# A change to a kernel

A Trainium2 kernel in Tile. Each change is traced through the code before it is run; then its result is given, and at the end why.

## The inputs

From the reference program:

~~~python
kernel_name = 'mk_conv_attn_hybrid_d2_conv_nchw256_99c4c0'
~~~

The reference program's inputs, by name, type and shape:

~~~text
x: float32 [2, 256, 48, 48]
L0_conv_Wq: float32 [256, 256]
L0_conv_bq: float32 [256]
L0_conv_Wk: float32 [256, 256]
L0_conv_bk: float32 [256]
L0_conv_Wv: float32 [256, 256]
L0_conv_bv: float32 [256]
L0_conv_Wp: float32 [64, 2]
L0_conv_bp: float32 [64]
L0_conv_Wfc: float32 [2304, 256]
L0_conv_w1: float32 [256, 1, 3, 3]
L0_conv_w2: float32 [256, 1, 3, 3]
L0_conv_rate1: float32 []
L0_conv_rate2: float32 []
L1_attn_W_in: float32 [1160, 256]
L1_attn_conv_w: float32 [640, 4]
L1_attn_conv_b: float32 [640]
L1_attn_dt_bias: float32 [8]
L1_attn_A_log: float32 [8]
L1_attn_Dp: float32 [8]
L1_attn_gnorm_w: float32 [512]
L1_attn_norm_w: float32 [256]
L1_attn_W_out: float32 [256, 512]
L1_ffn_Wg: float32 [256, 8]
L1_ffn_bg: float32 [8]
L1_ffn_W1: float32 [8, 256, 1024]
L1_ffn_b1: float32 [8, 1024]
L1_ffn_W2: float32 [8, 1024, 256]
L1_ffn_b2: float32 [8, 256]
~~~

## The kernel

This version passes the check below. Parts that the changes do not touch are left out, as marked.

~~~python
from contextlib import ExitStack
import numpy as np
import concourse.bass as bass
import concourse.tile as tile
from concourse import mybir
from concourse._compat import with_exitstack
F32 = mybir.dt.float32
I32 = mybir.dt.int32
AF = mybir.ActivationFunctionType
ALU = mybir.AluOpType
AX = mybir.AxisListType
P = 128
B, C, H, W = 2, 256, 48, 48
N = H * W
NH = C // P
HD = 64
PAD = 3
QR, QC = 8, 16
NRB, NCB = H // QR, W // QC
NKEY = (QR + 2 * PAD) * (QC + 2 * PAD)
NEG = -3.0e38
DI, DS, SH = 512, 64, 8
NK = DI // P
CONV = DI + 2 * DS
NM = CONV // P
TB = QR * W
NJ = TB // P
NBLK = N // TB
E, HID = 8, 1024
NHC = HID // P
# ... lines 31 to 34 left out
RW = C + 4
BIG = 2 * P
KBIG, KSML = NT // BIG, NT // P
EARLY = -((-2 * N + E * (BIG - 1)) // BIG)
NBIG = -((-2 * NT + E * (BIG - 1)) // BIG)
# ... lines 40 to 49 stand in the diff
    for _use in _uses.split():
        BANKS[_use] = _uses.split()[0], _n
def _columns(*parts):
    d, n = {}, 0
    for name, k in parts:
# ... lines 55 to 57 left out
_VEC, NVEC = _columns(
    ("bq", NH), ("bk", NH), ("bv", NH), ("bp", 1), ("wp", 2), ("w1", NH * 9), ("w2", NH * 9), ("norm_w", NH),
    ("gnorm_w", NK), ("conv_w", NM * 4), ("conv_b", NM), ("Dp", NK),
)
_ROW, NROW = _columns(("dt_bias", SH), ("A_log", SH), ("bg", E), ("rate1", 1), ("rate2", 1))
_CST, NCST = _columns(
    ("ident", P), ("le", P), ("lt", P), ("group", P), ("lin", W), ("rank", E), ("tri", E * E), ("base", E),
    ("eid", E), ("kbig", E * KBIG), ("ksml", E * KSML), ("iota", NBIG), ("tok", NJ),
)
def bcast(ap, axis, shape):
# ... lines 68 to 100 stand in the diff
        self.ctx, self.tc, self.nc = ctx, tc, tc.nc
        self.ins, self.out = ins, out
    def pool(self, name, bufs, ctx=None, **kw):
        return (ctx or self.ctx).enter_context(self.tc.tile_pool(name=name, bufs=bufs, **kw))
    def bank(self, use):
        tag, n = BANKS[use]
        return self.ps.tile([P, 512], F32, tag=tag, name=tag, bufs=n)
    def setup(self):
        nc, ins = self.nc, self.ins
        self.ps = self.pool("ps", 1, space=bass.MemoryType.PSUM)
# ... lines 111 to 114 left out
        nc.sync.dma_start(cst, ins["cst"])
        vec = const.tile([P, NVEC], F32, name="vec")
        nc.sync.dma_start(vec, ins["vec"])
        row = const.tile([P, NROW], F32, name="row")
        nc.sync.dma_start(row, ins["row"].to_broadcast([P, NROW]))
        self.c = {k: cst[:, a:b] for k, (a, b) in _CST.items()}
        self.v = {k: vec[:, a:b] for k, (a, b) in _VEC.items()}
        self.r = {k: row[:, a:b] for k, (a, b) in _ROW.items()}
# ... lines 123 to 126 left out
        nc.vector.memset(self.ones, 1.0)
    def rsqrt(self, out, in_, eps, scale=1.0):
        nc = self.nc
        k = in_.shape[-1]
# ... lines 131 to 139 stand in the diff
            k = piece.shape[0]
            self.nc.tensor.transpose(ps[: piece.shape[-1], n : n + k], piece, self.ident[:k, :k])
            n += k
    def layer0_setup(self, ctx):
        nc, ins, v, r = self.nc, self.ins, self.v, self.r
        wts = self.pool("l0w", 1, ctx)
        w = {}
        for k in ("Wq", "Wk", "Wv"):
            w[k] = wts.tile([P, NH, C], F32, name=k)
            nc.sync.dma_start(w[k], ins[k].rearrange("(h p) o -> p h o", p=P))
        new = lambda name, shape: wts.tile(shape, F32, name=name)
        bq8, bkp, rbv = (new(k, [P, NH]) for k in ("bq8", "bkp", "rbv"))
# ... lines 152 to 154 left out
        w2r = new("w2r", [P, NH * 9])
        nc.vector.tensor_scalar(w2r, v["w2"], r["rate2"], None, ALU.mult)
        pec, per = new("pec", [P, W]), new("per", [P, H])
        nc.vector.tensor_scalar(pec, self.c["lin"], v["wp"][:, 0:1], None, ALU.mult)
        nc.vector.tensor_scalar(per, self.c["lin"], v["wp"][:, 1:2], None, ALU.mult)
        if PE_TAPS:
            diag = new("diag", [P, NH, PE_TAPS, P])
            for h in range(NH):
                for i, k in enumerate(TAPS[:PE_TAPS]):
                    nc.gpsimd.tensor_scalar(diag[:, h, i, :], self.ident, v["w1"][:, 9 * h + k : 9 * h + k + 1], None, ALU.mult)
            w["diag"] = diag
        self.l0 = dict(w, bq8=bq8, bkp=bkp, rbv=rbv, w2r=w2r, pec=pec, per=per)
# ... lines 167 to 172 stand in the diff
        for h in range(NH):
            x = xn[:, h, :]
            nc.sync.dma_start(x, self.ins["x"][b, h * P : (h + 1) * P, :])
            st = self.small.tile([P, 6, 6], F32, tag="gst", name="gst", bufs=2)
            for i in range(6):
                nc.vector.bn_stats(st[:, i, :], x[:, i * 384 : (i + 1) * 384])
            mv = self.small.tile([P, 2], F32, tag="gmv", name="gmv")
            nc.vector.bn_aggr(mv, st)
            ps = self.bank("keys")
            nc.tensor.matmul(ps[:, 0:1], lhsT=self.c["group"], rhs=mv[:, 0:1], start=True, stop=True)
            mean = self.small.tile([P, 1], F32, tag="gmean", name="gmean")
            nc.vector.tensor_copy(mean, ps[:, 0:1])
            d = self.small.tile([P, 1], F32, tag="gd", name="gd")
            nc.vector.tensor_sub(d, mv[:, 0:1], mean)
            vd = self.small.tile([P, 1], F32, tag="gvd", name="gvd")
            nc.vector.scalar_tensor_tensor(vd, d, d, mv[:, 1:2], ALU.mult, ALU.add)
            ps = self.bank("keys")
            nc.tensor.matmul(ps[:, 0:1], lhsT=self.c["group"], rhs=vd, start=True, stop=True)
            rstd = self.small.tile([P, 1], F32, tag="grstd", name="grstd")
            self.rsqrt(rstd, ps[:, 0:1], 1e-5)
            nc.vector.tensor_scalar(x, x, mean, rstd, ALU.subtract, ALU.mult)
            yield
        self.xn = xn
# ... lines 196 to 210 stand in the diff
        cols = slice(rb * TB, (rb + 1) * TB)
        val = self.att.tile([P, NJ, C], F32, tag="v", name="v", bufs=1)
        for j in range(NJ):
            ps = self.bank("keys")
            tok = slice(rb * TB + j * P, rb * TB + (j + 1) * P)
            self.project(ps[:, :C], lambda k: xn[:, k, tok], lambda k: l0["Wv"][:, k, :])
            nc.scalar.copy(val[:, j, :], ps[:, :C])
        nc.sync.dma_start(self.values[b][cols, :].rearrange("(j p) c -> p j c", p=P), val)
# ... lines 219 to 236 stand in the diff
        cols = slice(rb * TB, (rb + 1) * TB)
        for h in range(NH):
            ps = self.bank("keys")
            self.project(ps[:, :TB], lambda k: l0["Wq"][:, k, h * P : (h + 1) * P], lambda k: xn[:, k, cols])
            nc.scalar.activation(
                q[:, h].rearrange("p b (r c) -> p r b c", r=QR), ps[:, :TB].rearrange("p (r b c) -> p r b c", r=QR, b=NCB),
# ... lines 243 to 251 stand in the diff
            if PE_TAPS:
# ... lines 253 to 262 stand in the diff
                src, dst = grid(xn[:, h, :], H)[:, ri, ci], own[:, ro, co]
                w = self.v["w1"][:, 9 * h + k : 9 * h + k + 1]
                if i == 0 and PE_TAPS:
# ... lines 266 to 270 left out
                if i % 2 == 0:
                    yield
            nc.scalar.activation(own, own, AF.Relu)
# ... lines 274 to 279 stand in the diff
                x = grid(row["res"][:, h, :], QR)[:, ro, co]
                self.nc.vector.scalar_tensor_tensor(
                    x, row["hid"][:, h, ri.start - rb * QR + 1 : ri.stop - rb * QR + 1, ci], self.l0["w2r"][:, 9 * h + k : 9 * h + k + 1], x,
# ... lines 283 to 307 stand in the diff
                ps = self.bank("att")
                nc.tensor.matmul(
                    ps[:, :nkey], lhsT=row["q"][rows, h, cb, :],
                    rhs=key[rows, h, r0 - rb * QR + PAD : r1 - rb * QR + PAD, c0:c1], start=True, stop=True,
                )
                nc.vector.tensor_tensor_reduce(
                    prob[:, j, :nkey], ps[:, :nkey], mask[:, :nkey], 1.0, NEG, ALU.add, ALU.max, top[:, j : j + 1]
# ... lines 315 to 317 left out
            for j in range(2):
                nc.scalar.activation(
                    prob[:, j, :nkey], prob[:, j, :nkey], AF.Exp, bias=ntop[:, j : j + 1], accum_out=den[:, j : j + 1]
# ... lines 321 to 323 left out
            for j in range(2):
                nc.scalar.activation(prob[:, j, :nkey], prob[:, j, :nkey], AF.Copy, scale=rden[:, j : j + 1])
            yield
            pt = att.tile([P, 2, 3, P], F32, tag="pt", name="pt")
            for j in range(2):
                ps = self.bank("att")
                for i, (k0, nk) in enumerate(chunks):
                    nc.tensor.transpose(ps[:nk, i * P : (i + 1) * P], prob[:, j, k0 : k0 + nk], self.ident)
                nc.scalar.copy(pt[:step, j, : nch - 1, :].rearrange("p i q -> p (i q)"), ps[:step, : (nch - 1) * P])
                nc.scalar.copy(pt[:last, j, nch - 1, :], ps[:last, (nch - 1) * P : nch * P])
            yield
            po = self.bank("av")
            for i, (k0, nk) in enumerate(chunks):
                for j in range(2):
                    a = 2 * h + j
                    nc.tensor.matmul(
                        po[j * HD : (j + 1) * HD, :P], lhsT=val[:nk, i, a * HD : (a + 1) * HD], rhs=pt[:nk, j, i, :],
                        start=i == 0, stop=i == nch - 1,
                    )
            x = grid(row["res"][:, h, :], QR)[:, :, cb * QC : (cb + 1) * QC]
# ... lines 344 to 360 stand in the diff
                if 0 <= rb - 1 < NRB:
                    streams.append(self.layer0_queries(rb - 1, rows[b]))
                if rb == NRB and b + 1 < B:
                    streams[-1] = chain(streams[-1], self.group_norm(b + 1))
                if 0 <= rb < NRB:
# ... lines 366 to 373 stand in the diff
        new = lambda name, shape: wts.tile(shape, F32, name=name)
        win = new("win", [P, NH, DI + CONV])
        nc.sync.dma_start(win, ins["W_in"][:, : DI + CONV].rearrange("(h p) o -> p h o", p=P))
        wdg = new("wdg", [P, NH, SH + E])
        nc.sync.dma_start(wdg[:, :, :SH], ins["W_in"][:, DI + CONV :].rearrange("(h p) o -> p h o", p=P))
        nc.sync.dma_start(wdg[:, :, SH:], ins["Wg"].rearrange("(h p) o -> p h o", p=P))
        wout = new("wout", [P, NK, C + E])
        nc.sync.dma_start(wout[:, :, :C], ins["W_out"].rearrange("(h p) o -> p h o", p=P))
# ... lines 382 to 384 left out
        dph = new("dph", [P, NK])
        nc.vector.tensor_scalar(dph, v["Dp"], 0.5, None, ALU.mult)
        with ExitStack() as tmp:
            wo = self.pool("wo", 1, tmp).tile([P, NH, DI], F32, name="wo")
            nc.sync.dma_start(wo, ins["W_outT"].rearrange("(h p) o -> p h o", p=P))
            ps = self.bank("front")
            for k in range(NK):
                self.project(
                    ps[:, k * E : (k + 1) * E], lambda h: wo[:, h, k * P : (k + 1) * P], lambda h: wdg[:, h, SH:]
                )
            self.project(ps[:, NK * E : (NK + 1) * E], lambda h: self.ones, lambda h: wdg[:, h, SH:])
            nc.vector.tensor_copy(wout[:, :, C:], ps[:, : NK * E].rearrange("p (k e) -> p k e", k=NK))
            sg = new("sg", [P, E])
            nc.vector.tensor_copy(sg, ps[:, NK * E : (NK + 1) * E])
        for k in range(NH):
            for w in (win[:, k, :], wdg[:, k, :SH]):
                nc.gpsimd.tensor_scalar(w, w, v["norm_w"][:, k : k + 1], None, ALU.mult)
        for k in range(NK):
            w = wout[:, k, :]
            nc.gpsimd.tensor_scalar(w, w, v["gnorm_w"][:, k : k + 1], None, ALU.mult)
        states = [new(f"state{i}", [P, NK, P]) for i in range(2)]
        for s in states:
            nc.gpsimd.memset(s, 0.0)
# ... lines 408 to 413 stand in the diff
        tiny = lambda name, n=NJ: small.tile([P, n], F32, tag=name, name=name)
        x = self.res.tile([P, NH, TB], F32, tag="x", name="x", bufs=1)
        nc.sync.dma_start(x, self.x[b][blk])
        t = m.tile([P, NJ, C], F32, tag="t", name="t", bufs=1)
        st = small.tile([P, NJ, 6], F32, tag="lst", name="lst")
        mv = small.tile([P, NJ, 2], F32, tag="lmv", name="lmv")
        for j in range(NJ):
            ps = self.bank("front")
            self.transposes(ps, [x[:, h, j * P : (j + 1) * P] for h in range(NH)])
            nc.scalar.copy(t[:, j, :], ps[:, :C])
# ... lines 424 to 437 left out
        tr = m.tile([P, NJ, C], F32, tag="tr", name="tr", bufs=3)
# ... lines 439 to 445 left out
        xnt = m.tile([P, NH, 3 + TB], F32, tag="xnt", name="xnt", bufs=3)
        if blk == 0:
            nc.gpsimd.memset(xnt[:, :, 0:3], 0.0)
        else:
            nc.gpsimd.tensor_copy(xnt[:, :, 0:3], self.xnt[b][:, :, TB:])
        self.xnt[b] = xnt
        for k in range(NH):
            ps = self.bank("front")
            self.transposes(ps, [t[:, j, k * P : (k + 1) * P] for j in range(NJ)])
            nc.scalar.copy(xnt[:, k, 3:], ps[:, :TB])
        yield
        pd = self.bank("front")
        for j in range(NJ):
            cols = slice(3 + j * P, 3 + (j + 1) * P)
            self.project(pd[:, j * 16 : (j + 1) * 16], lambda k: xnt[:, k, cols], lambda k: wdg[:, k, :])
# ... lines 461 to 464 left out
        ga = small.tile([P, NJ, E], F32, tag="ga", name="ga", bufs=3)
# ... lines 466 to 470 left out
        ps = self.bank("front")
# ... lines 472 to 474 left out
        nc.scalar.copy(flat(sums), ps[:, : NJ * SH])
        nc.vector.tensor_scalar(flat(a), ps[:, : NJ * SH], -1.0, None, ALU.mult)
        ps = self.bank("front")
        nc.tensor.transpose(ps[: NJ * SH, :P], flat(a), self.ident)
        cum = small.tile([NJ * SH, P], F32, tag="cum", name="cum")
        nc.vector.tensor_copy(cum, ps[: NJ * SH, :P])
        g = b * NBLK + blk
# ... lines 482 to 487 stand in the diff
        wc = self.v["conv_w"]
        cc = m.tile([P, TB], F32, tag="cc", name="cc")
        for i in (NM - 1, *range(NM - 1)):
            ps = self.bank("xbc")
            self.project(ps[:, : 3 + TB], lambda k: win[:, k, DI + i * P : DI + (i + 1) * P], lambda k: xnt[:, k, :])
            nc.scalar.activation(
                xc[:, i, :], ps[:, 3 : 3 + TB], AF.Identity, bias=self.v["conv_b"][:, i : i + 1],
                scale=wc[:, 4 * i + 3 : 4 * i + 4],
            )
            for k in range(3):
# ... lines 498 to 504 stand in the diff
            if i == NM - 1:
                for k in range(2):
                    nc.sync.dma_start(cc[k * DS : (k + 1) * DS, :], xc[DS:P, NM - 1, :])
        rows = m.tile([P, NJ, RW], F32, tag="rows", name="rows")
        gl = small.tile([P, NJ, E], F32, tag="gl", name="gl", bufs=3)
        block.update(
            xc=xc, cc=cc, gl=gl, rows=rows, mv2=small.tile([P, NJ, 2], F32, tag="mv2", name="mv2"),
            rs2=small.tile([P, NJ], F32, tag="rs2", name="rs2"),
        )
        yield
    def softplus(self, x):
# ... lines 516 to 522 left out
        nc.vector.tensor_sub(c, e, c)
        nc.vector.reciprocal(e, w)
        nc.vector.tensor_mul(c, c, e)
# ... lines 526 to 531 stand in the diff
        n = blk * NJ + j
        cols = slice(j * P, (j + 1) * P)
        hp = lambda ap: ap.rearrange("p (s q) -> p s q", s=SH)
        kq = lambda ap: ap.rearrange("p (k q) -> p k q", k=NK)
        row = m.tile([P, SH, P], F32, tag="row", name="row")
        nc.sync.dma_start(
# ... lines 538 to 544 stand in the diff
        end = small.tile([P, NK], F32, tag="end", name="end")
        nc.gpsimd.tensor_copy(end, ec[:, :, P - 1])
        mt = row
        for s in range(SH):
            nc.scalar.activation(mt[:, s, :], row[:, s, :], AF.Relu, bias=sums[:, j, s : s + 1])
        nc.scalar.activation(mt, mt, AF.Exp, scale=-1.0)
# ... lines 551 to 564 stand in the diff
        nc.vector.tensor_tensor(mt, mt, bcast(gm, 1, [P, SH, P]), ALU.mult)
        if n > 0:
            m2 = ec
            nc.gpsimd.tensor_tensor(m2, bcast(cc[:, cols], 1, [P, NK, P]), ec, ALU.mult)
        yield
        ps = self.bank("scan")
        for k in range(NK):
            self.project(
# ... lines 573 to 575 left out
        z = m.tile([P, DI], F32, tag="z", name="z")
        nc.scalar.activation(z, ps, AF.Tanh, scale=0.5)
# ... lines 578 to 580 left out
        pst = self.bank("scan")
        for k in range(2):
            nc.tensor.matmul(
                pst[k * DS : (k + 1) * DS, :C], lhsT=btt, rhs=hp(xw)[:, k::2, :], start=True, stop=True
            )
        new = self.state[b] = m.tile([P, NK, DS], F32, tag="state", name="state")
# ... lines 587 to 589 left out
        else:
            nc.vector.tensor_tensor(new, old, bcast(end, 2, [P, NK, DS]), ALU.mult)
            nc.vector.tensor_add(new, pst, new)
        for k in range(2):
            rows = slice(k * DS, (k + 1) * DS)
            nc.scalar.activation(l1["states"][n % 2][rows, :, rows], new[rows], AF.Copy, scale=0.5)
        py = self.bank("py")
        for s in range(SH):
            nc.tensor.matmul(
                py[s % 2 * HD : (s % 2 + 1) * HD, s // 2 * P : (s // 2 + 1) * P],
                lhsT=xd[:, s * HD : (s + 1) * HD], rhs=mt[:, s, :], start=s < 2, stop=n == 0 and s >= SH - 2,
            )
        yield
        if n > 0:
            for k in range(NK):
                nc.tensor.matmul(
                    py[:, k * P : (k + 1) * P], lhsT=l1["states"][(n - 1) % 2][:, k, :], rhs=m2[:, k, :],
                    start=False, stop=k == NK - 1,
                )
        y = m.tile([P, DI], F32, tag="y", name="y")
        for k in range(NK):
            nc.vector.scalar_tensor_tensor(
                kq(y)[:, k], xc[:, k, cols], l1["dph"][:, k : k + 1], kq(py)[:, k], ALU.mult, ALU.add
# ... lines 613 to 616 left out
    def mamba_tail(self, j, block):
        nc, l1, small, m = self.nc, self.l1, self.small, self.m
        y, g = block["y", j], block["g"]
        sq = m.tile([P, DI], F32, tag="z", name="sq")
        nc.scalar.activation(sq, y, AF.Square)
        nc.gpsimd.tensor_add(sq[:, :C], sq[:, :C], sq[:, C:])
        nc.gpsimd.tensor_add(sq[:, :P], sq[:, :P], sq[:, P:C])
        yield
        ps = self.bank("tail")
        for k in range(NK):
            nc.tensor.matmul(
                ps[:, : C + E], lhsT=y[:, k * P : (k + 1) * P], rhs=l1["wout"][:, k, :], start=k == 0, stop=k == NK - 1
            )
        nc.tensor.matmul(ps[:, C + E : C + E + 1], lhsT=sq[:, :P], rhs=self.ones[:, 0:1], start=True, stop=True)
        rg = small.tile([P, 1], F32, tag="rg", name="rg")
        self.rsqrt(rg, ps[:, C + E : C + E + 1], 1e-5, 1.0 / DI)
        h = block["tr"][:, j, :]
        nc.vector.scalar_tensor_tensor(h, ps[:, :C], rg, h, ALU.mult, ALU.add)
        nc.vector.scalar_tensor_tensor(
            block["gl"][:, j, :], ps[:, C : C + E], rg, block["ga"][:, j, :], ALU.mult, ALU.add
        )
        yield
        t0 = g * TB + j * P
        put = nc.sync.dma_start(self.out[t0 : t0 + P, :], h)
        self.alone(put, "sums", "no tile adds to these tokens yet")
        self.firsts.append(put.ins)
        st = small.tile([P, 6], F32, tag="lst2", name="lst2")
        mv, rs = block["mv2"][:, j, :], block["rs2"][:, j : j + 1]
        nc.vector.bn_stats(st, h)
        nc.vector.bn_aggr(mv, st)
        self.rsqrt(rs, mv[:, 1:2], 1e-5)
        nc.vector.tensor_scalar(block["rows"][:, j, :C], h, mv[:, 0:1], rs, ALU.subtract, ALU.mult)
        if j == NJ - 1:
            yield
            shape = [P, NJ, E]
            dm = small.tile([P, NJ], F32, tag="dm", name="dm")
            nc.vector.tensor_sub(dm, block["mean"][:, :, 0], block["mv2"][:, :, 0])
            lg = small.tile(shape, F32, tag="lg", name="lg")
            nc.vector.tensor_tensor(lg, bcast(dm, 2, shape), bcast(l1["sg"], 1, shape), ALU.mult)
            nc.vector.tensor_add(lg, lg, block["gl"])
            nc.vector.tensor_tensor(lg, lg, bcast(block["rs2"], 2, shape), ALU.mult)
            nc.vector.tensor_tensor(lg, lg, bcast(self.r["bg"], 1, shape), ALU.add)
# ... lines 659 to 684 stand in the diff
        rank = bcast(self.c["rank"], 1, shape)
        def first_max(name, x):
            top = small.tile([P, NJ], F32, tag=f"top{name}", name="top")
# ... lines 688 to 696 left out
        rest = small.tile(shape, F32, tag="rest", name="rest")
        nc.vector.scalar_tensor_tensor(rest, oh1, NEG, lg, ALU.mult, ALU.add)
        top2, oh2, _ = first_max("2", rest)
        both = small.tile(shape, F32, tag="both", name="both")
        nc.vector.tensor_add(both, oh1, oh2)
        ps = self.bank("tail")
# ... lines 703 to 705 left out
        before = small.tile([P, NJ + 1, E], F32, tag="before", name="before")
        nc.vector.tensor_copy(before[:, 0, :], self.base)
        for j in range(NJ):
            nc.vector.tensor_add(before[:, j + 1, :], before[:, j, :], ps[:, (NJ + j) * E : (NJ + j + 1) * E])
        self.base = before[:, NJ, :]
        place = small.tile(shape, F32, tag="place", name="place")
        nc.vector.tensor_tensor(
            place, before[:, :NJ, :], ps[:, 0 : NJ * E].rearrange("p (j e) -> p j e", j=NJ), ALU.add
        )
        slot = small.tile([P, 2, NJ], F32, tag="slot", name="slot")
        for i, oh in enumerate((oh1, oh2)):
            nc.vector.tensor_tensor(oh, oh, place, ALU.mult)
            nc.vector.tensor_reduce(slot[:, i, :], oh, AX.X, ALU.add)
        index = small.tile([P, 2, NJ], I32, tag="index", name="index")
        nc.vector.tensor_copy(index, slot)
# ... lines 721 to 726 left out
        nc.vector.tensor_copy(rows[:, :, C], s)
        nc.vector.tensor_mul(rows[:, :, C + 1], e, s)
        nc.vector.tensor_copy(rows[:, :, C + 2], pick1)
        nc.vector.tensor_scalar(rows[:, :, C + 3], self.c["tok"], float(g * TB), None, ALU.add)
        for j in range(NJ):
            for i in range(2):
                put = nc.gpsimd.indirect_dma_start(
                    self.xs, bass.IndirectOffsetOnAxis(ap=index[:, i, j : j + 1], axis=0), rows[:, j, :], None
                )
                self.alone(put, "rows", "no two rows go to one place, and none to one that is being read")
                self.puts.append(put.ins)
    def experts_setup(self):
        nc = self.nc
        self.xs = self.dram.tile([PADR + P, RW], F32, name="xs")
        put = nc.sync.dma_start(self.xs[PADR : PADR + P, :], self.ins["pad"])
        self.alone(put, "rows", "apart from all other rows")
        self.pads = [put.ins]
        put = nc.sync.dma_start(self.out[NT : NT + P, :], self.ins["pad"][:, :C])
        self.alone(put, "sums", "apart from all tokens")
        self.base = self.c["base"]
        self.puts, self.firsts, self.last = [], [put.ins], None
        self.used = self.const.tile([P, E], F32, name="used")
        nc.vector.memset(self.used, 0.0)
    def alone(self, put, group, reason):
        self.tc.declare_no_dep(put.ins, group=group, reason=reason)
        self.tc.add_to_no_dep_group(group, put.ins)
    def after(self, put, group, members, reason):
        for i in members:
            self.tc.add_manual_dep(
                put.ins, i.name, mybir.DependencyInfo(mybir.DependencyClass.Sync, mybir.DependencyReason.DATA),
                reason=reason,
            )
        self.tc.declare_no_dep(put.ins, group=group, keep=members, reason=reason)
        self.tc.add_to_no_dep_group(group, put.ins)
    def tables(self, ctx, big, sml):
# ... lines 762 to 772 left out
        def before(name, n):
# ... lines 774 to 778 left out
        def tiles(name, n, rows, start, m, spare):
# ... lines 780 to 794 left out
            first = new(name + "first", [P, m])
# ... lines 796 to 799 left out
            step = new(name + "step", [P, m])
# ... lines 801 to 819 left out
        if sml:
            rest, start = new("rest", [P, E]), new("start2", [P, E])
# ... lines 822 to 839 left out
    def experts(self, items):
        nc, ins = self.nc, self.ins
        sp, wp, hp = nc.sync, self.ew, self.eh
        def load(table, i, nb):
# ... lines 844 to 852 left out
            self.after(get, "rows", waits, "the rows, put there without an order")
            with self.tc.issue_after(get.ins):
                v = sp.value_load(reg[0:1, 1, i : i + 1], min_val=0, max_val=(E - 1) * P)
                self.last = sp.dma_start(w, ins["We"][bass.ds(v, P), :]).ins
            return w, xg, rank[:, i : i + 1], nb
        def run(w, xg, rank, nb):
            n = nb * P
            w1 = w[:, : NH * HID].rearrange("p (k o) -> p k o", k=NH)
            w2 = w[:, NH * HID : NH * HID + NHC * C].rearrange("p (k o) -> p k o", k=NHC)
            b1 = w[:, NH * HID + NHC * C : NH * HID + NHC * C + NHC]
            b2 = w[:, EW - C :]
            xt = hp.tile([P, NH, BIG], F32, tag="xt", name="xt")
            ps = self.bank("att")
            for k in range(NH):
# ... lines 867 to 870 left out
            nc.vector.tensor_copy(xt[:, :, :n], ps[:, : NH * n].rearrange("p (k q) -> p k q", k=NH))
# ... lines 872 to 879 left out
            hid = hp.tile([P, NHC, BIG], F32, tag="hid", name="hid")
            for c in range(NHC):
                ps = self.bank("att")
                for k in range(NH):
                    nc.tensor.matmul(
                        ps[:, :n], lhsT=w1[:, k, c * P : (c + 1) * P], rhs=xt[:, k, :n],
                        start=k == 0, stop=k == NH - 1,
                    )
                nc.scalar.activation(hid[:, c, :n], ps[:, :n], AF.Gelu, bias=b1[:, c : c + 1])
# ... lines 889 to 891 left out
            for i in range(nb):
                po = self.bank("po")[:, :C]
                for c in range(NHC):
                    nc.tensor.matmul(
                        po, lhsT=hid[:, c, i * P : (i + 1) * P], rhs=w2[:, c, :], start=c == 0, stop=c == NHC - 1
                    )
                y = hp.tile([P, C], F32, tag="y", name="y", bufs=4)
# ... lines 899 to 903 left out
                self.after(put, "sums", waits, "the tokens themselves, and the sums of the tile before")
                self.firsts.append(put.ins)
                yield
        before = iter(())
        for i, item in enumerate(items):
            t = run(*load(*item))
            for _ in range(4):
                next(t)
                yield
            yield from before
            yield i
            before = t
        yield from before
    def run(self):
        self.setup()
        self.mamba_setup()
        self.experts_setup()
        self.x = [self.dram.tile([NBLK, P, NH, TB], F32, name=f"x{b}") for b in range(B)]
        self.res = self.pool("res", 4)
        with ExitStack() as l1:
            self.m = self.pool("m", 2, l1)
            mambas = [self.mamba_steps(b) for b in range(B)]
# ... lines 926 to 951 stand in the diff
            big, sml = self.tables(ffn, NBIG - EARLY, NSML)
            self.fill(ffn)
            n, order = NBIG - EARLY, []
# ... lines 955 to 961 stand in the diff
def _masks():
    def often(i, n, size, block):
        lo, hi = max(0, i * block - PAD), min(size, (i + 1) * block + PAD)
        m = np.zeros((block, hi - lo), np.float64)
        for q in range(block):
            for d in range(-PAD, PAD + 1):
# ... lines 968 to 971 left out
    out = np.zeros((9, P, NKEY), np.float32)
    for a, rb in enumerate((0, 1, NRB - 1)):
        for b, cb in enumerate((0, 1, NCB - 1)):
            r, c = often(rb, NRB, H, QR), often(cb, NCB, W, QC)
# ... lines 976 to 979 left out
def _constants():
# ... lines 981 to 983 left out
    parts = {
# ... lines 985 to 991 left out
    cst = np.concatenate([np.asarray(parts[k], np.float32) for k in _CST], axis=1)
    pad = np.zeros((P, RW), np.float32)
    pad[:, C + 3] = NT + i
    return {"cst": cst, "amask": _masks(), "pad": pad}
def _arrays(i):
    i = {k: np.asarray(a) for k, a in i.items()}
    l0 = lambda k: i["L0_conv_" + k]
    at = lambda k: i["L1_attn_" + k]
    ff = lambda k: i["L1_ffn_" + k]
    cols = lambda a: a.reshape(-1, P).T
    taps = lambda a, k: a.reshape(-1, P, k).transpose(1, 0, 2).reshape(P, -1)
    vec = {
        "bq": cols(l0("bq")), "bk": cols(l0("bk")), "bv": cols(l0("bv")), "bp": cols(np.tile(l0("bp"), 2)),
        "wp": np.tile(l0("Wp"), (2, 1)), "w1": taps(l0("w1"), 9), "w2": taps(l0("w2"), 9),
        "norm_w": cols(at("norm_w")), "gnorm_w": cols(at("gnorm_w")), "conv_w": taps(at("conv_w"), 4),
        "conv_b": cols(at("conv_b")), "Dp": cols(np.repeat(at("Dp"), HD)),
    }
    row = {
        "dt_bias": at("dt_bias"), "A_log": at("A_log"), "bg": ff("bg"),
        "rate1": l0("rate1").reshape(1), "rate2": l0("rate2").reshape(1),
    }
    byp = lambda a, k: a.reshape(E, k, P, -1).transpose(0, 2, 1, 3).reshape(E, P, -1)
    experts = np.concatenate(
        [byp(ff("W1"), NH), byp(ff("W2"), NHC), byp(ff("b1"), NHC), np.tile(ff("b2")[:, None, :], (1, P, 1))], axis=2
    )
    out = {
        "x": i["x"].reshape(B, C, N),
        "Wq": l0("Wq").T, "Wk": l0("Wk").T, "Wv": l0("Wv").T,
        "W_in": at("W_in").T, "W_out": at("W_out").T, "W_outT": at("W_out"),
        "Wg": ff("Wg"), "We": experts.reshape(E * P, EW),
        "vec": np.concatenate([vec[k] for k in _VEC], axis=1),
        "row": np.concatenate([row[k] for k in _ROW])[None, :],
# ... lines 1024 to 1026 left out
def kernel(**inputs):
# ... lines 1028 to 1031 left out
    ins = {
# ... lines 1033 to 1041 left out
~~~

## The check

Each version is built for the chip and then run in the instruction-level simulator with its race detector on. The run must end, and the outputs must be finite and agree with the reference within bounds. A version can fail by a data race, a semaphore race, a deadlock, NaN or inf, wrong values, a read of memory that it has not written, or a refusal by the build. The simulator fills memory that was never written with NaN and refuses most reads of bytes that still belong to an earlier tile. Tile gives a tile its slot at its first write; tiles of one tag take their slots in the order in which the code first writes them, while other ready work may be reordered; a deadlock over slots is found when the kernel is built.

## Change 1, to the kernel above

~~~diff
--- before.py
+++ after.py
@@ -40,10 +40,12 @@
 NSML = (2 * NT + E * (P - 1)) // P - 2 * NBIG
 EW = NH * HID + NHC * C + NHC + C
 TAPS = (4, 0, 3, 6, 2, 5, 8, 1, 7)
+NSTT = 6
 PE_TAPS = 3
 RESERVE = 3
 LEAD = 3
-AHEAD = 300, 0, 0, 0, 0
+SLOTS = NBLK + 2
+EARLY1 = 2
 LAST = NRB + 1
 BANKS = {}
 for _n, _uses in ((2,"keys att"),(1,"po av conv"),(1,"front"),(1,"xbc"),(1,"scan"),(1,"py"),(1,"tail")):
@@ -68,33 +70,38 @@
     return ap.unsqueeze(axis).to_broadcast(shape)
 def grid(ap, r):
     return ap.rearrange("p (r c) -> p r c", r=r)
-def together(*streams):
-    streams = list(streams)
-    while streams:
-        for s in list(streams):
-            if next(s, StopIteration) is StopIteration:
-                streams.remove(s)
-        yield
-def chain(*streams):
-    for s in streams:
-        yield from s
-def part(stream):
-    for s in stream:
-        yield
-        if s is not None:
-            return
-def ahead(tc, stream, by):
-    while True:
-        tc.cur_priority -= by
-        try:
-            mark = next(stream)
-        except StopIteration:
-            return
-        finally:
-            tc.cur_priority += by
-        yield mark
-def drain(stream):
-    for _ in stream:
+class Steps:
+    def __init__(self, stream, n):
+        self.stream, self.n = iter(stream), n
+    def __iter__(self):
+        return self.stream
+def chain(*parts):
+    def steps():
+        for part in parts:
+            yield from part
+    return Steps(steps(), sum(part.n for part in parts))
+def merge(*parts):
+    def steps():
+        left = [[0, i, part] for i, part in enumerate(parts)]
+        while left:
+            p = min(left, key=lambda p: ((p[0] + 0.5) / max(p[2].n, 1), p[1]))
+            if next(p[2].stream, StopIteration) is StopIteration:
+                left.remove(p)
+            else:
+                p[0] += 1
+                yield
+    return Steps(steps(), sum(part.n for part in parts))
+def counted(n):
+    return lambda f: lambda *args: Steps(f(*args), n)
+def take(part, n):
+    def steps():
+        for _ in range(n):
+            if next(part.stream, StopIteration) is StopIteration:
+                return
+            yield
+    return Steps(steps(), n)
+def drain(part):
+    for _ in part:
         pass
 class Kernel:
     def __init__(self, ctx, tc, ins, out):
@@ -131,9 +138,17 @@
         t = self.small.tile([P, k], F32, tag=f"rs{k}", name="rs")
         nc.vector.tensor_scalar(t, in_, scale, eps, ALU.mult, ALU.add)
         nc.gpsimd.tensor_tensor(out, t, self.half[:, :k], ALU.pow)
-    def project(self, ps, lhs, rhs):
+    def project(self, ps, lhs, rhs, first=None):
         for k in range(NH):
-            self.nc.tensor.matmul(ps, lhsT=lhs(k), rhs=rhs(k), start=k == 0, stop=k == NH - 1)
+            i = self.nc.tensor.matmul(ps, lhsT=lhs(k), rhs=rhs(k), start=k == 0, stop=k == NH - 1)
+            if k == 0:
+                self.follow(i, first)
+    def follow(self, inst, first):
+        if first is not None:
+            self.tc.add_manual_dep(
+                inst.ins, first.ins.name, mybir.DependencyInfo(mybir.DependencyClass.Sync, mybir.DependencyReason.DATA),
+                reason="the tile that the results go to",
+            )
     def transposes(self, ps, pieces):
         n = 0
         for piece in pieces:
@@ -167,6 +182,7 @@
         self.values = [self.dram.tile([N, C], F32, name=f"values{b}") for b in range(B)]
         self.img = self.pool("img", 1, ctx)
         self.att = self.pool("att", 2, ctx)
+    @counted(NH)
     def group_norm(self, b):
         nc = self.nc
         xn = self.img.tile([P, NH, N], F32, tag="xn", name="xn")
@@ -196,15 +212,17 @@
     def ring(self, rows, name, rb, pad):
         tile_ = rows[rb][name] = self.img.tile([P, NH, QR + 2 * pad, W], F32, tag=name, name=name, bufs=3)
         above = rows[rb - 1][name] if rb > 0 else None
+        first = None
         if above is not None:
-            self.nc.scalar.copy(tile_[:, :, 0:pad, :], above[:, :, QR : QR + pad, :])
-        return tile_, above
+            first = self.nc.scalar.copy(tile_[:, :, 0:pad, :], above[:, :, QR : QR + pad, :])
+        return tile_, above, first
     def taps(self, rb, order=TAPS):
         for k in order:
             di, dj = k // 3 - 1, k % 3 - 1
             r0, r1 = max(rb * QR, -di), min((rb + 1) * QR, H - di)
             c0, c1 = max(0, -dj), min(W, W - dj)
             yield k, slice(r0 + di, r1 + di), slice(c0 + dj, c1 + dj), slice(r0 - rb * QR, r1 - rb * QR), slice(c0, c1)
+    @counted(2)
     def layer0_keys(self, b, rb, rows):
         nc, l0 = self.nc, self.l0
         xn = self.xn
@@ -219,18 +237,19 @@
         yield
         pe = self.att.tile([P, QR, W], F32, tag="pe", name="pe", bufs=1)
         shape = [P, QR, W]
-        key, above = self.ring(rows, "key", rb, PAD)
+        key, above, first = self.ring(rows, "key", rb, PAD)
         nc.gpsimd.tensor_tensor(
             pe, bcast(l0["pec"], 1, shape), bcast(l0["per"][:, rb * QR : (rb + 1) * QR], 2, shape), ALU.add
         )
         for h in range(NH):
             ps = self.bank("keys")
-            self.project(ps[:, :TB], lambda k: l0["Wk"][:, k, h * P : (h + 1) * P], lambda k: xn[:, k, cols])
+            self.project(ps[:, :TB], lambda k: l0["Wk"][:, k, h * P : (h + 1) * P], lambda k: xn[:, k, cols], first)
             own = key[:, h, PAD : PAD + QR, :]
             nc.vector.scalar_tensor_tensor(own, grid(ps[:, :TB], QR), l0["bkp"][:, h : h + 1], pe, ALU.add, ALU.add)
         if above is not None:
             nc.scalar.copy(above[:, :, PAD + QR :, :], key[:, :, PAD : 2 * PAD, :])
         yield
+    @counted(NH)
     def layer0_queries(self, rb, rows):
         nc, l0, xn = self.nc, self.l0, self.xn
         q = rows[rb]["q"] = self.att.tile([P, NH, NCB, P], F32, tag="q", name="q")
@@ -243,9 +262,10 @@
                 AF.Identity, bias=l0["bq8"][:, h : h + 1], scale=HD ** -0.5,
             )
             yield
+    @counted(2 * (NSTT // 2) + 1)
     def layer0_conv1(self, rb, rows):
         nc, xn = self.nc, self.xn
-        hid, above = self.ring(rows, "hid", rb, 1)
+        hid, above, first = self.ring(rows, "hid", rb, 1)
         for h in range(NH):
             own = hid[:, h, 1 : 1 + QR, :]
             base = None
@@ -253,10 +273,12 @@
                 ps = self.bank("conv")
                 base = grid(ps[:, :TB], QR)
                 for i, (k, ri, ci, ro, co) in enumerate(self.taps(rb, TAPS[:PE_TAPS])):
-                    nc.tensor.matmul(
+                    mm = nc.tensor.matmul(
                         base[:, ro, co], lhsT=self.l0["diag"][:, h, i, :], rhs=grid(xn[:, h, :], H)[:, ri, ci],
                         start=i == 0, stop=i == PE_TAPS - 1,
                     )
+                    if i == 0:
+                        self.follow(mm, first)
             side = (1, 7) if rb else (7, 1)
             rest = [k for k in TAPS[PE_TAPS:] if k not in side]
             for i, (k, ri, ci, ro, co) in enumerate(self.taps(rb, (*side, *rest) if PE_TAPS else TAPS)):
@@ -274,6 +296,7 @@
         if above is not None:
             nc.scalar.copy(above[:, :, 1 + QR :, :], hid[:, :, 1:2, :])
         yield
+    @counted(9)
     def layer0_conv2(self, b, rb, row):
         for k, ri, ci, ro, co in self.taps(rb):
             for h in range(NH):
@@ -283,25 +306,28 @@
                     ALU.mult, ALU.add,
                 )
             yield
-        self.nc.sync.dma_start(self.x[b][rb], row["res"])
-    def attend(self, b, rb, cb, row):
+    @counted(4)
+    def attend(self, b, rb, cb, row, h):
         nc, l0, att, key = self.nc, self.l0, self.att, row["key"]
         r0, r1 = max(0, rb * QR - PAD), min(H, (rb + 1) * QR + PAD)
         c0, c1 = max(0, cb * QC - PAD), min(W, (cb + 1) * QC + PAD)
         nc_, nkey = c1 - c0, (r1 - r0) * (c1 - c0)
         step = P // nc_ * nc_
         chunks = [(i, min(step, nkey - i)) for i in range(0, nkey, step)]
-        mask = att.tile([P, NKEY], F32, tag="mask", name="mask")
-        kind = lambda i, n: 0 if i == 0 else 2 if i == n - 1 else 1
-        nc.sync.dma_start(mask[:, :nkey], self.ins["amask"][kind(rb, NRB) * 3 + kind(cb, NCB), :, :nkey])
-        val = att.tile([P, 3, C], F32, tag="val", name="val")
-        values = self.values[b].rearrange("(r c) o -> r c o", r=H)
-        for i, (k0, nk) in enumerate(chunks):
-            a = r0 + k0 // nc_
-            nc.sync.dma_start(val[:nk, i, :], values[a : a + nk // nc_, c0:c1, :])
+        if h == 0:
+            mask = att.tile([P, NKEY], F32, tag="mask", name="mask")
+            kind = lambda i, n: 0 if i == 0 else 2 if i == n - 1 else 1
+            nc.sync.dma_start(mask[:, :nkey], self.ins["amask"][kind(rb, NRB) * 3 + kind(cb, NCB), :, :nkey])
+            val = att.tile([P, 3, C], F32, tag="val", name="val")
+            values = self.values[b].rearrange("(r c) o -> r c o", r=H)
+            for i, (k0, nk) in enumerate(chunks):
+                a = r0 + k0 // nc_
+                nc.sync.dma_start(val[:nk, i, :], values[a : a + nk // nc_, c0:c1, :])
+            row["mask", cb], row["val", cb] = mask, val
+        mask, val = row["mask", cb], row["val", cb]
         nch, last = len(chunks), chunks[-1][1]
-        for h in range(NH):
-            prob = att.tile([P, 2, NKEY], F32, tag="prob", name="prob", bufs=3)
+        if 1:
+            prob = att.tile([P, 2, NKEY], F32, tag="prob", name="prob", bufs=2)
             top, ntop, den, rden = (self.small.tile([P, 2], F32, tag=k, name=k) for k in ("top", "ntop", "den", "rden"))
             for j in range(2):
                 rows = slice(j * HD, (j + 1) * HD)
@@ -344,17 +370,27 @@
             nc.vector.scalar_tensor_tensor(x, grid(po[:, :P], QR), l0["rbv"][:, h : h + 1], x, ALU.add, ALU.add)
             yield
     def layer0_values(self, b, rb, row):
-        res = row["res"] = self.res.tile([P, NH, TB], F32, tag="res", name="res", bufs=3)
-        cols = slice(rb * TB, (rb + 1) * TB)
-        self.nc.sync.dma_start(res, self.ins["x"][b, :, cols].rearrange("(h p) n -> p h n", p=P))
-        yield from together(
-            self.attend(b, rb, 1, row), chain(self.attend(b, rb, 0, row), self.attend(b, rb, 2, row))
+        def start():
+            res = row["res"] = self.res.tile([P, NH, TB], F32, tag="res", name="res", bufs=3)
+            cols = slice(rb * TB, (rb + 1) * TB)
+            self.nc.sync.dma_start(res, self.ins["x"][b, :, cols].rearrange("(h p) n -> p h n", p=P))
+            yield
+        def end():
+            self.nc.sync.dma_start(self.x[b][rb], row["res"])
+            yield
+        att = lambda cb, h: self.attend(b, rb, cb, row, h)
+        before, self.rest = self.rest, chain(att(2, 1), Steps(end(), 1))
+        return chain(
+            Steps(start(), 1), merge(
+                self.layer0_conv2(b, rb, row),
+                chain(merge(before, att(0, 0)), merge(att(0, 1), att(1, 0)), merge(att(1, 1), att(2, 0))),
+            )
         )
-        yield from self.layer0_conv2(b, rb, row)
     def layer0_steps(self):
         rows = [[{} for _ in range(NRB)] for _ in range(B)]
-        yield from self.group_norm(0)
-        for step in range(LAST + NRB + 2):
+        out = []
+        self.rest = Steps((), 0)
+        for step in range(LAST + NRB + 3):
             streams = []
             for b in range(B):
                 rb = step - b * LAST
@@ -366,8 +402,12 @@
                     streams.append(chain(self.layer0_keys(b, rb, rows[b]), self.layer0_conv1(rb, rows[b])))
                 if 0 <= rb - 2 < NRB:
                     streams.append(self.layer0_values(b, rb - 2, rows[b][rb - 2]))
-            yield from together(*streams)
-            yield step
+                if rb - 2 == NRB:
+                    streams.append(self.rest)
+                    self.rest = Steps((), 0)
+            out.append(merge(*streams))
+        out[0] = chain(self.group_norm(0), out[0])
+        return out
     def mamba_setup(self):
         nc, ins, r, v = self.nc, self.ins, self.r, self.v
         wts = self.pool("l1w", 1)
@@ -408,6 +448,7 @@
         self.l1 = dict(win=win, wdg=wdg, wout=wout, na=na, dph=dph, sg=sg, states=states)
         self.cum = self.dram.tile([B * NBLK, NJ * SH, P], F32, name="cum")
         self.state, self.xnt = {}, {}
+    @counted(4)
     def mamba_norm(self, b, blk, block):
         nc, l1, small, m = self.nc, self.l1, self.small, self.m
         wdg = l1["wdg"]
@@ -482,6 +523,7 @@
         nc.sync.dma_start(self.cum[g], cum)
         block.update(g=g, xnt=xnt, dt=dt, sums=sums, ga=ga, tr=tr, mean=mv)
         yield
+    @counted(NM + 1)
     def mamba_conv(self, block):
         nc, small, m, win, xnt = self.nc, self.small, self.m, self.l1["win"], block["xnt"]
         xc = m.tile([P, NM, TB], F32, tag="xc", name="xc")
@@ -498,7 +540,7 @@
                 nc.vector.scalar_tensor_tensor(
                     xc[:, i, :], ps[:, k : k + TB], wc[:, 4 * i + k : 4 * i + k + 1], xc[:, i, :], ALU.mult, ALU.add
                 )
-            th = m.tile([P, TB], F32, tag="th", name="th", bufs=1)
+            th = m.tile([P, TB], F32, tag="th", name="th", bufs=2)
             nc.scalar.activation(th, xc[:, i, :], AF.Tanh, scale=0.5)
             nc.vector.scalar_tensor_tensor(xc[:, i, :], th, 1.0, xc[:, i, :], ALU.add, ALU.mult)
             yield
@@ -526,6 +568,7 @@
         nc.scalar.activation(w, w, AF.Ln)
         nc.vector.tensor_add(w, w, c)
         nc.vector.scalar_tensor_tensor(x, x, 0.0, w, ALU.max, ALU.add)
+    @counted(5)
     def scan_chunk(self, b, blk, j, block):
         nc, small, l1, m = self.nc, self.small, self.l1, self.m
         xnt, xc, cc, sums = (block[k] for k in ("xnt", "xc", "cc", "sums"))
@@ -538,7 +581,7 @@
             row.rearrange("p s t -> p (s t)"),
             self.cum[block["g"], j * SH : (j + 1) * SH, :].rearrange("s t -> (s t)").unsqueeze(0).to_broadcast([P, SH * P]),
         )
-        ec = m.tile([P, NK, P], F32, tag="ec", name="ec")
+        ec = m.tile([P, NK, P], F32, tag="ec", name="ec", bufs=1)
         for k in range(2):
             rows = slice(k * DS, (k + 1) * DS)
             nc.scalar.activation(ec[rows], row[rows, k::2, :], AF.Exp, scale=-1.0)
@@ -551,14 +594,14 @@
         pg = self.bank("scan")
         nc.tensor.matmul(pg[:, 0:P], lhsT=xc[0:DS, NM - 1, cols], rhs=cc[0:DS, cols], start=True, stop=True)
         nc.tensor.transpose(pg[:, P : P + DS], xc[0:DS, NM - 1, cols], self.ident[:DS, :DS])
-        gm = m.tile([P, P], F32, tag="gm", name="gm")
+        gm = m.tile([P, P], F32, tag="gm", name="gm", bufs=1)
         nc.vector.scalar_tensor_tensor(gm, pg[:, 0:P], 0.25, self.c["le"], ALU.mult, ALU.mult)
-        btt = m.tile([P, DS], F32, tag="btt", name="btt")
+        btt = m.tile([P, DS], F32, tag="btt", name="btt", bufs=1)
         nc.scalar.activation(btt, pg[:, P : P + DS], AF.Copy, scale=0.5)
         yield
         ps = self.bank("scan")
         self.transposes(ps, [xc[:, k, cols] for k in range(NK)])
-        xd = m.tile([P, DI], F32, tag="xd", name="xd")
+        xd = m.tile([P, DI], F32, tag="xd", name="xd", bufs=1)
         nc.vector.tensor_tensor(hp(xd), hp(ps), bcast(block["dt"][:, j, :], 2, [P, SH, HD]), ALU.mult)
         xw = m.tile([P, DI], F32, tag="xw", name="xw", bufs=1)
         nc.gpsimd.tensor_tensor(hp(xw), hp(xd), mt[:, :, P - 1 : P].to_broadcast([P, SH, HD]), ALU.mult)
@@ -659,26 +702,22 @@
             self.gate(g, lg, block["rows"])
         yield
     def mamba_steps(self, b):
-        blocks, tail = [{} for _ in range(NBLK)], iter(())
+        blocks, tail, out = [{} for _ in range(NBLK)], Steps((), 0), []
         for step in range(NBLK + 2):
-            def scan(blk, tail):
-                for j in range(NJ):
-                    yield from together(ahead(self.tc, self.scan_chunk(b, blk, j, blocks[blk]), AHEAD[0]), ahead(self.tc, tail, AHEAD[1]))
-                    tail = self.mamba_tail(j, blocks[blk])
-                self.tail = tail
             streams = []
             if step >= 2:
-                streams.append(scan(step - 2, tail))
+                scans = []
+                for j in range(NJ):
+                    scans.append(merge(self.scan_chunk(b, step - 2, j, blocks[step - 2]), tail))
+                    tail = Steps(self.mamba_tail(j, blocks[step - 2]), 3 + (j == NJ - 1))
+                streams.append(chain(*scans))
             if 1 <= step <= NBLK:
-                streams.append(ahead(self.tc, self.mamba_conv(blocks[step - 1]), AHEAD[2]))
+                streams.append(self.mamba_conv(blocks[step - 1]))
             if step < NBLK:
-                streams.append(ahead(self.tc, self.mamba_norm(b, step, blocks[step]), AHEAD[3]))
-            yield from together(*streams)
-            if step >= 2:
-                tail = self.tail
-            if step == NBLK + 1:
-                yield from tail
-            yield step
+                streams.append(self.mamba_norm(b, step, blocks[step]))
+            out.append(merge(*streams))
+        out.append(tail)
+        return out
     def gate(self, g, lg, rows):
         nc, small = self.nc, self.small
         shape = [P, NJ, E]
@@ -926,26 +965,20 @@
             with ExitStack() as l0:
                 self.layer0_setup(l0)
                 steps = self.layer0_steps()
-                lead, slots = LEAD, NBLK + 2
-                for _ in range(lead):
-                    drain(part(steps))
-                total, done = LAST + NRB + 2 - lead, 0
-                for slot in range(slots):
-                    n = -((slot + 1) * -total // slots) - done
-                    done += n
-                    streams = [part(mambas[0])]
-                    if n:
-                        streams.append(chain(*[part(steps) for _ in range(n)]))
-                    if slot >= slots - 2:
-                        streams.append(part(mambas[1]))
-                    drain(together(*streams))
+                drain(chain(*steps[:LEAD]))
+                rest = steps[LEAD:]
+                cut = lambda i: len(rest) * i // SLOTS
+                for i in range(SLOTS):
+                    streams = [mambas[0][i], chain(*rest[cut(i) : cut(i + 1)])]
+                    if i >= SLOTS - EARLY1:
+                        streams.append(mambas[1][i - SLOTS + EARLY1])
+                    drain(merge(*streams))
             with ExitStack() as ffn:
+                drain(mambas[0][-1])
                 self.experts_pools(ffn, 2)
                 table, = self.tables(ffn, EARLY, 0)
-                tiles = ahead(self.tc, self.experts([(table, i, 2) for i in range(EARLY)]), AHEAD[4])
-                for blk in range(NBLK):
-                    n = (blk + 1) * (EARLY - RESERVE) // NBLK - blk * (EARLY - RESERVE) // NBLK
-                    drain(together(part(mambas[1]), chain(*[part(tiles) for _ in range(n)])))
+                tiles = Steps(self.experts([(table, i, 2) for i in range(EARLY)]), EARLY * 7)
+                drain(merge(take(tiles, 7 * (EARLY - RESERVE)), chain(*mambas[1][EARLY1:])))
                 drain(tiles)
         with ExitStack() as ffn:
             self.experts_pools(ffn, 3)
@@ -955,7 +988,7 @@
             for i in range(n):
                 order.append((big, i, 2))
                 order += [(sml, k, 1) for k in range(i * NSML // n, (i + 1) * NSML // n)]
-            drain(self.experts(order))
+            drain(Steps(self.experts(order), 1))
 @with_exitstack
 def tile_kernel(ctx, tc, ins, out):
     Kernel(ctx, tc, ins, out).run()
~~~

### Trace

1. The diff, in order:
   - Constants: adds `NSTT`, `SLOTS = NBLK + 2`, `EARLY1 = 2`; drops `AHEAD`; `LEAD = 3` stays.
   - Helpers: `together`, `ahead`, `part` give way to `Steps`, `chain`, `merge`, `counted`, `take`; these set only the order in which code is traced.
   - `project`/`follow`: a manual dependency from the first matmul to the ring copy (PSUM tags keys, conv).
   - `ring`: also returns that copy.
   - `attend`: one head per call; `mask` and `val` are kept in `row`; `prob` goes from 3 to 2 slots.
   - `layer0_conv2`: loses the store to `self.x`.
   - `layer0_values`: stores in `end()`, deferred through `self.rest`.
   - `layer0_steps`: returns a list, one step longer.
   - Mamba: `th` gets 2 slots; `ec`, `gm`, `btt`, `xd` get 1; `mamba_steps` returns a list.
   - `run`: new interleaving of layer 0, the mambas and the experts.

2. Constants. N = 2304, TB = 8·48 = 384, NBLK = 6, NRB = 6, LAST = 7, NM = 640/128 = 5. `layer0_steps` returns 7+6+3 = 16 steps, 0 to 15. `SLOTS` is 8.

3. Are generators run too early when the lists are built? `layer0_values` is now a plain function, but `attend`, `layer0_conv2`, `mamba_tail` and `scan_chunk` have `yield`, so their bodies run only at `next`. `row["key"]`, `self.xn` and `block["y", j]` are looked up then. Only `self.rest` changes while building, in step order. This closes.

4. Does `self.rest` cross batches? Batch 0 has `values` at steps 2 to 7; at step 8 `rb - 2 == NRB` appends the rest and resets it. Batch 1 starts `values` at step 9 and flushes at step 15, the last one. Each deferred head runs exactly once.

5. `val` and `mask`, 2 slots. The stages are merge(previous cb 2 head 1, cb 0 head 0), merge(cb 0 h 1, cb 1 h 0), merge(cb 1 h 1, cb 2 h 0). The new cb 0 takes the slot of the previous cb 1, which is finished; cb 1 takes the previous cb 2; cb 2 takes cb 0. At most two column blocks are live. This closes.

6. `key` has 3 slots and `q` has 2. Does the deferred head hold a slot that a newer tile needs while sharing PSUM tag "keys" with it? In a regular step, queries have n = 2, keys plus conv1 n = 2+7 = 9, and values n = 1 + (9+25) = 35. Values go at 0.014, 0.043, and so on; keys at 0.056 and 0.167; queries at 0.25. The second values item is the deferred head's first step, which holds its QK matmuls in `bank("att")`. It is traced before the second keys item, where `ring` writes the new key tile, and before the first query. So the readers that release `key[rb-3]` and `q[rb-3]` precede, in tag order, the banks that wait for that release. `follow` further keeps a key bank from being taken before the key tile. At step 8, the rest's first item (0.1) also precedes the second keys item (0.167). No cycle appears.

7. Is the removed store placed before its reader? The old order put `self.nc.sync.dma_start(self.x[b][rb], row["res"])` at the end of the same step's `layer0_values`, so draining steps 0 to 2 traced the store of `x[0][0]`. Now `values(0)` at step 2 leaves `chain(att(2, 1), Steps(end(), 1))` in `self.rest`, and only `values(1)`, at step 3, takes it as `before`. `drain(chain(*steps[:LEAD]))` covers steps 0, 1 and 2. So after the lead, `x[0][0]` has not been written.

8. Slot 0. `rest` has 13 steps and cut is 0, 1, 3, 4, 6, 8, 9, 11, 13. Slot 0 is merge(`mambas[0][0]`, step 3). `mambas[0][0]` holds only `mamba_norm(0, 0)`, n = 4; step 3 has n = 2+9+35 = 46. The norm's first item sits at 0.5/4 = 0.125. Layer-0 items with (p+0.5)/46 < 0.125 are p = 0 to 5, so six items precede it. That first item has `nc.sync.dma_start(x, self.x[b][blk])`.

9. Where is `end()` for block 0? Within merge(before 5, att 4) the order by fraction is 0.1, 0.125, 0.3, 0.375, 0.5, 0.625, 0.7, 0.875, 0.9; `end` is the ninth, index 8. In the 25-item chain that is 8.5/25 = 0.34; three conv2 items (0.056, 0.167, 0.278) come first, so it has index 11, or 12 after `start()`. In step 3 that is 12.5/35 = 0.357, with three keys items and one query before it: index 16. It is traced at 16.5/46 = 0.359, well after the norm's read at 0.125.

10. Could dependencies put it right anyway? They follow the traced order: a read traced before the write becomes the earlier side of a write-after-read pair, so the store waits for the load. No other line writes `self.x`: its DRAM tile is made in `run` with no fill, and block 0's `end` is the sole writer of `x[0][0]`. The load therefore has no producer on any schedule.

11. Slot 1 for the same fault: `mambas[0][1]` = merge(conv n 6, norm n 4). Conv goes first at 0.083, and the norm's load is item 1, at 1.5/10 = 0.15. Steps 4 and 5 total 92 items; `end(1)` is index 16 of them, at 0.179. The load again precedes the store. In slot 2, `end(2)` lies in step 5, already drained in slot 1, so block 2 is sound. For batch 1, `norm(0)` runs in slot 6 while its `end` is in step 10, drained in slot 4.

12. Remaining places. `th` adds 384·4 = 1536 bytes, while `prob` loses 2·308·4 = 2464 bytes and `ec` 2048, so space shrinks. With `ec` at one slot, `m2 = ec` is last read by the py matmuls of its own chunk, traced before the next chunk starts through `chain(*scans)`. `drain(mambas[0][-1])` runs the last tail. No new operand form appears.

13. Weighing: the slots, the deferred heads and the PSUM tag order close. The certain fault is the load of `x[0][0]` in slot 0, traced ahead of its only store, with block 1 the same. It is no race, since the later store is ordered behind the load. The forecast is a read of DRAM never written; NaN downstream would be its consequence.

Verdict before the run: it reads memory that it has not written, or goes out of bounds (chance of passing: 4 in 100).

### Result

The version produced NaN or inf.

~~~text
NonfiniteError: x0_129 has 98304 nan elements, 100%
~~~

## Trying a fix

Steps 7 to 9 found it: x0_129 is batch 0's `self.x` tile, and its 98304 elements are 128·2·384, the whole block that `mamba_norm` loads before `end()` stores it. Step 11's slot 1 repeats it. `LEAD = 4` supplies the step that deferral added.

~~~diff
--- before.py
+++ after.py
@@ -44,5 +44,5 @@
 PE_TAPS = 3
 RESERVE = 3
-LEAD = 3
+LEAD = 4
 SLOTS = NBLK + 2
 EARLY1 = 2
~~~

Twelve steps remain, cut at 0, 1, 3, 4, 6, 7, 9, 10, 12. Batch 0's stores are traced in the lead or in slots 0, 1, 1, 2, 3, before norms in slots 0 to 5; batch 1's first two come in slots 4 and 5, before slots 6 and 7. No space total grows. The interleaving shifts, so a slot deadlock, or a later fault that the NaN hid, remains the smaller risk. Chance of passing: 84 in 100.

The patched version passed the check.

The pass confirms that one more step in the lead cures the missing producer, for block 1 as well; the patched version was not run on a chip. The patch keeps every part of the change except that step 3 is no longer interleaved with `mambas[0][0]`; the later steps shift among the slots. Starting `mambas[0]` one slot later would be another place to mend, which was not tried. The forecast's cuts and slots recount correctly.

## Why change 1 failed

Trace order decides: a load traced before its only store gets no producer, because dependencies follow the order in which the code is traced. Before the change the store ended the same step's `layer0_values`, so draining steps 0 to 2 covered block 0. A chip would be harmed too, reading whatever the DRAM held.

The trace in hindsight. The forecast had the right cause but the wrong form of failure. Steps 7 to 11 decided it, and their fractions and cuts recount correctly. Step 13 and the verdict missed the form: for "the forecast is a read of DRAM never written; NaN downstream would be its consequence", the check reported NaN elements as nonfinite and did not refuse an unwritten read. The PSUM order of step 6 and the slots of steps 5 and 12 also stand in the patched version, so its pass supports them in the simulator. Step 1 is loose in "PSUM tags keys, conv": `BANKS[_use] = _uses.split()[0], _n` gives the use `conv` the tag `po`, which changes nothing in the verdict. Its "these set only the order in which code is traced" holds for the new helpers, not for `ahead`: that one also ran `tc.cur_priority -= by`, with 300 for `scan_chunk`, so its removal changes a scheduling priority as well. This does not bear on the missing producer. No second fault showed.

To carry over. When a change moves a store into a later step of an interleaved schedule, recount the lead and the merge fractions to see that each consumer's load is still traced after its store. Unwritten DRAM showed up in this check as a NaN report.
